# A change to a kernel

A Trainium2 kernel in raw Bass. Each change is traced through the code before it is run; then its result is given, and at the end why.

## The inputs

From the reference program:

~~~python
kernel_name = 'mk_gnn_resnorm_d1_gnn_r8_62d724'
~~~

The reference program's inputs, by name, type and shape:

~~~text
x: float32 [8192, 256]
src: int32 [131072]
dst: int32 [131072]
edge_attr_64: float32 [131072, 64]
L0_gnn_w_e: float32 [64, 256]
L0_gnn_b_e: float32 [256]
L0_gnn_w1: float32 [256, 256]
L0_gnn_b1: float32 [256]
L0_gnn_w2: float32 [256, 256]
L0_gnn_b2: float32 [256]
L0_gnn_bn1_g: float32 [256]
L0_gnn_bn1_b: float32 [256]
L0_gnn_in_w: float32 [768, 256]
L0_gnn_in_b: float32 [768]
L0_gnn_out_w: float32 [256, 256]
L0_gnn_out_b: float32 [256]
L0_gnn_bn2_g: float32 [256]
L0_gnn_bn2_b: float32 [256]
L0_gnn_m_w1: float32 [256, 512]
L0_gnn_m_b1: float32 [512]
L0_gnn_m_w2: float32 [512, 256]
L0_gnn_m_b2: float32 [256]
L0_gnn_bn3_g: float32 [256]
L0_gnn_bn3_b: float32 [256]
~~~

## The kernel

This version passes the check below. Parts that the changes do not touch are left out, as marked.

~~~python
from contextlib import ExitStack
import concourse.bass as bass
from concourse import mybir
fp32 = mybir.dt.float32
f32r = mybir.dt.float32r
i32 = mybir.dt.int32
ALU = mybir.AluOpType
ACT = mybir.ActivationFunctionType
AX = mybir.AxisListType
N, C, E, ED = 8192, 256, 131072, 64
H, NPG = 4, 32
DH = C // H
CC = C // 128
P = 128
TG = 8
GE = TG * P
NG = E // GE
PG = TG // 2
NP = NG * PG
IT = 32
GI = NG // IT
TI = GI * PG // 2
ND = NP // 2
NB = N // IT
NX = 8
NM = 8
NEA = 3
AHEAD = 3
XB = 16
XB_ROWS = N // XB // P
XB_PAIR = XB * PG + 16
SLACK = 1
BN_SCALE = 1.0 / (1.0 + 1e-5) ** 0.5
LN_EPS = 1e-5
PER = N // NG
V_INB, V_B1, V_B2, V_G1, V_A1, V_OB, V_G2, V_A2, V_MB1, V_MB2, V_G3, V_A3 = (
    0, 6, 8, 10, 12, 14, 16, 18, 20, 24, 26, 28)
NV = 30
NODE_TURNS = 13
LAST_START = ND + 3
NODE_START = [TI * (j + 2) - 1 for j in range(IT - 1)] + [LAST_START]
TURNS = LAST_START + NODE_TURNS
EA_PE = XB_PAIR // PG + 1
def nodes_in(turn):
    return [(j, turn - at) for j, at in enumerate(NODE_START) if 0 <= turn - at < NODE_TURNS]
def heads_in(turn):
    return [(i, turn - TI * i + 1) for i in range(IT) if 0 <= turn - TI * i + 1 < 2 * TI]
class Kept:
    pass
def gnn_layer(nc, t, out):
    k = Kept()
    k.t, k.out = t, out
    k.sum_dram = nc.dram_tensor("sum_dram", (N, C), fp32, kind="Internal").ap()
    k.oT_dram = nc.dram_tensor("oT_dram", (IT, P, CC, NB), fp32, kind="Internal").ap()
    k.xb_dram = nc.dram_tensor("xb_dram", (N, C), fp32, kind="Internal").ap()
    with ExitStack() as ctx:
        def sb(name, shape, dt=fp32):
            return ctx.enter_context(nc.sbuf_tensor(name, shape, dt))
        k.bank = [ctx.enter_context(nc.psum_tensor(f"bank{n}", [P, 512], fp32)) for n in range(6)]
        k.EA, k.G = k.bank[0:4], k.bank[4]
        k.both = ctx.enter_context(nc.psum_tensor("both", [P, 1024], fp32))
        k.X = [k.both[:, 0:512], k.bank[5], k.both[:, 512:1024]]
        k.aggT = sb("aggT", [P, CC, N])
        k.ident, k.iota = sb("ident", [P, P]), sb("iota", [P, P])
        k.even, k.eps = sb("even", [P, 1]), sb("eps", [P, 1])
        k.vecT = sb("vecT", [P, NV])
        k.s12 = sb("s12", [P, 8])
        k.c0, k.c3, k.mb1 = sb("c0", [P, CC]), sb("c3", [P, CC]), sb("mb1", [P, 4])
        k.fold = sb("fold", [P, CC])
        k.base_i, k.bad_i = sb("base_i", [P, P], i32), sb("bad_i", [P, 1], i32)
        k.lohi = sb("lohi", [P, 6])
        k.srcs = sb("srcs", [P, NG * TG], i32)
        k.rel = sb("rel", [P, NG, TG])
        k.we = sb("we", [P, C])
        k.be_rows, k.be_hl = sb("be_rows", [P, C]), sb("be_hl", [P, C], f32r)
        k.be_ones = sb("be_ones", [P, P], f32r)
        k.xrow = sb("xrow", [P, 2, XB_ROWS, C])
        k.iwT, k.owT = sb("iwT", [P, CC, 3 * C]), sb("owT", [P, CC, C])
        k.w1, k.w2 = sb("w1", [P, CC, C]), sb("w2", [P, CC, C])
        k.m1, k.m2 = sb("m1", [P, CC, 2 * C]), sb("m2", [P, 4, C])
        k.xg = sb("xg", [P, NX, 2 * C])
        k.ea = sb("ea", [P, NEA, 4 * P])
        k.mh, k.ml = sb("mh", [P, NM, 2 * C], f32r), sb("ml", [P, NM, 2 * C], f32r)
        k.onehot = sb("onehot", [P, 2, TG, P], f32r)
        k.agg = sb("agg", [P, C])
        k.xT = sb("xT", [P, 3, CC, NB])
        k.qT, k.kT = sb("qT", [P, CC, NB]), sb("kT", [P, CC, NB])
        k.vn = sb("vn", [P, 2, C])
        k.dif, k.probT = sb("dif", [P, 2 * H, NPG]), sb("probT", [P, 2 * H, P])
        k.ex = k.prob = k.dif
        k.mx, k.sm, k.rs = sb("mx", [P, 2 * H]), sb("sm", [P, 2 * H]), sb("rs", [P, 2 * H])
        k.oT = sb("oT", [P, 2, CC, NB])
        k.h1, k.o, k.z = sb("h1", [P, CC, NB]), sb("o", [P, CC, NB]), sb("z", [P, CC, NB])
        k.h2 = sb("h2", [P, 4, NB])
        k.xn, k.y = sb("xn", [P, 2, 2, C]), sb("y", [P, 1, 2, C])
        k.dst_g = k.h2[:, :, :].rearrange("p c n -> p (c n)").bitcast(i32)
        k.dst_p = k.oT[:, :, :, :].rearrange("p a c (g t) -> p (a c g) t", t=TG).bitcast(i32)
        k.gammas = k.xn[:, :, :, :].rearrange("p a b c -> p (a b) c")[:, 0:3, :]
        k.r = k.y[:, 0, :, :]
        k.stats, k.mv = sb("stats", [P, 2, 6]), sb("mv", [P, 2, 2])
        k.logv, k.root = sb("logv", [P, 2]), sb("root", [P, 2])
        k.rstd, k.fix = sb("rstd", [P, 2]), sb("fix", [P, 2])
        program(nc, k)
def program(nc, k):
    t, EA, G, X = k.t, k.EA, k.G, k.X
    aggT, ident, vecT, s12 = k.aggT, k.ident, k.vecT, k.s12
    xg, ea, mh, ml, onehot = k.xg, k.ea, k.mh, k.ml, k.onehot
    with ExitStack() as ctx:
        def sem(name):
            return ctx.enter_context(nc.semaphore(name))
# ... lines 111 to 122 left out
        s_bias, s_spread = sem("s_biases_made"), sem("s_base_copied")
# ... lines 124 to 129 left out
            "s_group_summed", "s_agg_copied", "s_agg_transposed", "s_agg_added"))
        s_oh = sem("s_onehot_made")
        s_pre = [sem(f"s_agg_preloaded_{n}") for n in range(2)]
        s_xT = [sem(f"s_xT_loaded_{n}") for n in range(3)]
        s_qc, s_v, s_vc = sem("s_q_k_copied"), sem("s_v"), sem("s_v_copied")
        s_sc, s_dif, s_exp, s_prob, s_soft = (sem(n) for n in (
            "s_scores", "s_scores_shifted", "s_exp", "s_probs", "s_softmax_chain"))
        s_av, s_oc = sem("s_attention_out"), sem("s_attention_out_copied")
        s_ost = [sem(f"s_oT_stored_{n}") for n in range(2)]
        s_p1, s_h1, s_p2, s_o, s_z = (sem(n) for n in ("s_w1_product", "s_h1", "s_w2_product",
                                                       "s_out_made", "s_z"))
        s_p3, s_h2, s_p4 = sem("s_m1_product"), sem("s_h2"), sem("s_m2_product")
        s_xn = [sem(f"s_x_rows_{n}") for n in range(2)]
        s_r, s_st, s_mv, s_log, s_root, s_rs, s_y = (sem(n) for n in (
            "s_row", "s_stats", "s_variance", "s_log_variance", "s_root", "s_rstd_chain", "s_y"))
        s_out = [sem(f"s_out_stored_{n}") for n in range(2)]
# ... lines 146 to 149 left out
        out_blocks = k.out.rearrange("(i b p) c -> i p b c", b=2, p=P)
        @block.sync
        def _(sp):
            def load_ea(n):
                if n >= NEA:
                    sp.wait_ge(s_prod, 2 * (n - NEA) + 2)
                sp.dma_start(ea[:, n % NEA, :], t["ea"][n, :, :]).then_inc(s_ea[n % NEA], 16)
            def load_xT(i):
                if i >= 3:
                    sp.wait_ge(s_o, i - 2)
                    sp.wait_ge(s_v, i - 2)
                sp.dma_start(k.xT[:, i % 3, :, :], t["xT"][i, :, :, :]).then_inc(s_xT[i % 3], 16)
            def preload(i):
                if i >= 2:
                    sp.wait_ge(s_pre[i % 2], 16 * (i // 2))
                sp.dma_start(aggT[:, :, i * NB:(i + 1) * NB],
                             t["xT"][i, :, :, :]).then_inc(s_pre[i % 2], 16)
# ... lines 167 to 177 left out
            def load_part(m):
                if m >= 2:
                    sp.wait_ge(s_xbst[m % 2], 16 * (m // 2))
                sp.dma_start(k.xrow[:, m % 2, :, :], x_parts[m, :, :, :]).then_inc(s_xrow[m % 2], 16)
            for m in range(2):
                load_part(m)
            for turn in range(TURNS):
# ... lines 185 to 193 left out
                    load_part(m + 1)
                if p == 3 and i + AHEAD < IT:
                    preload(i + AHEAD)
                if p == 5 and i + 1 < IT:
                    load_xT(i + 1)
                for h, step in heads_in(turn):
                    if step == 11:
                        sp.wait_ge(s_oc, h + 1)
                        sp.dma_start(k.oT_dram[h, :, :, :], k.oT[:, h % 2, :, :]
                                     ).then_inc(s_ost[h % 2], 16)
                for j, step in nodes_in(turn):
                    if step == 4:
                        if j == 0:
                            sp.wait_ge(s_scaled, 1)
                        if j >= 2:
                            sp.wait_ge(s_r, j - 1)
                        sp.dma_start(k.xn[:, j % 2, :, :], x_blocks[j, :, :, :]
                                     ).then_inc(s_xn[j % 2], 16)
                    if step == 12:
                        sp.wait_ge(s_y, j + 1)
                        sp.dma_start(out_blocks[j, :, :, :], k.y[:, 0, :, :]
                                     ).then_inc(s_out[j % 2], 16)
            def stored():
                for n in range(2):
                    sp.wait_ge(s_out[n], 16 * (IT // 2))
                    sp.wait_ge(s_ost[n], 16 * (IT // 2))
            with sp.If(sp.value_load(k.bad_i[0:1, 0:1], min_val=0, max_val=1) > 0):
                stored()
                sp.sem_inc(s_go, 1)
# ... lines 223 to 256 left out
        def _(act):
# ... lines 258 to 287 left out
            def attention(i, step):
                if step == 4:
                    if i == 0:
                        act.wait_ge(s_vec, 16)
                    biased(k.kT, X[0], vecT[:, V_INB + 2:V_INB + 4], ACT.Identity)
                    biased(k.qT, X[2], vecT[:, V_INB:V_INB + 2], ACT.Identity).then_inc(s_qc, 1)
                if step == 6:
                    act.wait_ge(s_dif, i + 1)
                    nc.scalar.activation(k.ex[:, :, :], k.dif[:, :, :], ACT.Exp,
                                         scale=DH ** -0.5).then_inc(s_exp, 1)
                if step == 9:
                    if i == IT - 1:
                        act.wait_ge(s_v, i + 1)
                    nc.scalar.copy(k.vn[:, :, :].rearrange("p b c -> p (b c)"), X[0][:, :]
                                   ).then_inc(s_vc, 1)
                if step == 11:
                    if i == IT - 1:
                        act.wait_ge(s_av, i + 1)
                    if i >= 2:
                        act.wait_ge(s_ost[i % 2], 16 * (i // 2))
                    nc.scalar.copy(k.oT[:, i % 2, :, :].rearrange("p c n -> p (c n)"), X[1][:, :]
                                   ).then_inc(s_oc, 1)
            def node(j, step):
                A, B, L, M, D = (X[1], X[1], X[1], X[2], X[2]) if j < IT - 1 else (
                    EA[0], EA[1], EA[2], EA[0], EA[1])
                if step == 1:
                    if j >= IT - 2:
                        act.wait_ge(s_p1, j + 1)
                    biased(k.h1, A, vecT[:, V_B1:V_B1 + 2], ACT.Relu).then_inc(s_h1, 1)
                if step == 5:
                    act.wait_ge(s_o, j + 1)
                    if j == 0:
                        act.wait_ge(s_bias, 1)
                    if j >= IT - 2:
                        act.wait_ge(s_p4, j)
                    for c in range(CC):
                        ins = nc.scalar.activation(k.z[:, c, :], k.o[:, c, :], ACT.Identity,
                                                   bias=k.c3[:, c:c + 1], scale=s12[:, 4 + c:5 + c])
                    ins.then_inc(s_z, 1)
                if step in (7, 8):
                    half = step - 7
                    if j >= IT - 3:
                        act.wait_ge(s_p3, 2 * j + half + 1)
                    biased(k.h2[:, 2 * half:2 * half + 2, :], (L, M)[half],
                           k.mb1[:, 2 * half:2 * half + 2], ACT.Relu).then_inc(s_h2, 1)
                if step == 11:
                    act.wait_ge(s_mv, j + 1)
                    if j >= IT - 3:
                        act.wait_ge(s_rs, 3 * j)
                    nc.scalar.activation(k.logv[:, :], k.mv[:, :, 1], ACT.Ln, bias=k.eps[:, 0:1]
                                         ).then_inc(s_log, 1)
                    act.wait_ge(s_log, j + 1)
                    nc.scalar.activation(k.root[:, :], k.logv[:, :], ACT.Exp, scale=-0.5
                                         ).then_inc(s_root, 1)
# ... lines 342 to 364 left out
        def _(dve):
            made = [0]
            def step_of(ins):
                ins.then_inc(s_own, 1)
                made[0] += 1
            def settle():
                dve.wait_ge(s_own, made[0])
# ... lines 372 to 412 left out
            settle()
            nc.vector.tensor_copy(k.bad_i[:, :], span).then_inc(s_spread, 1)
            def weights(turn):
                if turn == 1:
                    dve.wait_ge(s_gam, 16)
                    dve.wait_ge(s_ow, 16)
                    dve.wait_ge(s_w2, 16)
                    dve.wait_ge(s_m2, 16)
                    for n, (w, blocks) in enumerate(((k.w2, CC), (k.owT, CC), (k.m2, 4))):
                        ins = nc.vector.scalar_tensor_tensor(
                            w[:, :, :], w[:, :, :], BN_SCALE,
                            k.gammas[:, n:n + 1, :].to_broadcast([P, blocks, C]),
                            ALU.mult, ALU.mult)
                    ins.then_inc(s_scaled, 1)
                    dve.wait_ge(s_vec, 16)
                    for n, v in enumerate((V_G1, V_G2, V_G3)):
                        ins = nc.vector.tensor_scalar(s12[:, 2 * n:2 * n + 2], vecT[:, v:v + 2],
                                                      BN_SCALE, None, ALU.mult)
                    step_of(ins)
                if turn == 2:
                    settle()
                    nc.vector.tensor_tensor(s12[:, 6:8], s12[:, 0:2], s12[:, 2:4], ALU.add)
                    nc.vector.tensor_tensor(k.c0[:, :], s12[:, 0:2], vecT[:, V_B2:V_B2 + 2],
                                            ALU.mult)
                    nc.vector.tensor_tensor(k.fold[:, :], s12[:, 2:4], vecT[:, V_OB:V_OB + 2],
                                            ALU.mult)
                    step_of(nc.vector.tensor_tensor(k.c3[:, :], vecT[:, V_A1:V_A1 + 2],
                                                    vecT[:, V_A2:V_A2 + 2], ALU.add))
                    settle()
                    step_of(nc.vector.tensor_tensor(k.c0[:, :], k.c0[:, :], k.fold[:, :], ALU.add))
                    settle()
                    step_of(nc.vector.tensor_tensor(k.c0[:, :], k.c0[:, :], k.c3[:, :], ALU.add))
                    settle()
                    dve.wait_ge(s_fold, 1)
                    nc.vector.tensor_tensor(k.c0[:, :], k.c0[:, :], X[1][:, 0:2], ALU.add
                                            ).then_inc(s_c0, 1)
                    dve.wait_ge(s_c0, 1)
                    step_of(nc.vector.tensor_tensor(k.c3[:, :], k.c0[:, :],
                                                    vecT[:, V_MB2:V_MB2 + 2], ALU.add))
                    settle()
                    step_of(nc.vector.tensor_tensor(k.c3[:, :], k.c3[:, :], s12[:, 4:6], ALU.mult))
                    settle()
                    nc.vector.tensor_tensor(k.c3[:, :], k.c3[:, :], vecT[:, V_A3:V_A3 + 2],
                                            ALU.add)
                if turn == 3:
                    dve.wait_ge(s_mc, 1)
                    nc.vector.tensor_tensor(k.mb1[:, :], X[1][:, 4:8], vecT[:, V_MB1:V_MB1 + 4],
                                            ALU.add).then_inc(s_bias, 1)
            def low(q):
                dve.wait_ge(s_mh, q + 1)
                nc.vector.scalar_tensor_tensor(ml[:, q % NM, :], EA[q % 4][:, :], 0.0,
                                               mh[:, q % NM, :].bitcast(fp32), ALU.max,
                                               ALU.subtract).then_inc(s_ml, 1)
# ... lines 466 to 491 left out
            def attention(i, step):
                quarter = [slice(n * NPG, (n + 1) * NPG) for n in range(P // NPG)]
                scores = k.both[:, :].rearrange("p (h n) -> p h n", n=P)
                if step == 5:
                    dve.wait_ge(s_sc, i + 1)
                    for g in quarter:
                        ins = nc.vector.tensor_reduce(k.mx[g, :], scores[g, :, g], AX.X, ALU.max)
                    ins.then_inc(s_soft, 1)
                    dve.wait_ge(s_soft, 4 * i + 1)
                    for g in quarter:
                        ins = nc.vector.tensor_tensor(
                            k.dif[g, :, :], scores[g, :, g],
                            k.mx[g, :].unsqueeze(2).to_broadcast([NPG, 2 * H, NPG]), ALU.subtract)
                    ins.then_inc(s_dif, 1)
                if step == 7:
                    if i == IT - 1:
                        dve.wait_ge(s_exp, i + 1)
                    nc.vector.tensor_reduce(k.sm[:, :], k.ex[:, :, :], AX.X, ALU.add
                                            ).then_inc(s_soft, 1)
                    dve.wait_ge(s_soft, 4 * i + 2)
                    nc.vector.reciprocal(k.rs[:, :], k.sm[:, :]).then_inc(s_soft, 1)
                    dve.wait_ge(s_soft, 4 * i + 3)
                    nc.vector.tensor_tensor(k.prob[:, :, :], k.ex[:, :, :],
                                            k.rs[:, :].unsqueeze(2).to_broadcast([P, 2 * H, NPG]),
                                            ALU.mult).then_inc(s_soft, 1)
                    dve.wait_ge(s_soft, 4 * i + 4)
                    for g in quarter:
                        ins = nc.vector.transpose(k.probT[g, :, g], k.prob[g, :, :])
                    ins.then_inc(s_prob, 1)
            def node(j, step):
                B, D = (X[1], X[2]) if j < IT - 1 else (EA[1], EA[1])
                if step == 4:
                    dve.wait_ge(s_p2, j + 1)
                    if j >= IT - 2:
                        dve.wait_ge(s_p3, 2 * j)
                        dve.wait_ge(s_z, j)
                    for c in range(CC):
                        ins = nc.vector.scalar_tensor_tensor(
                            k.o[:, c, :], k.xT[:, j % 3, c, :], s12[:, 6 + c:7 + c],
                            B[:, c * NB:(c + 1) * NB], ALU.mult, ALU.add)
                    ins.then_inc(s_o, 1)
                if step == 9:
                    dve.wait_ge(s_p4, j + 1)
                    dve.wait_ge(s_xn[j % 2], 16 * (j // 2 + 1))
                    if j >= 1:
                        dve.wait_ge(s_out[(j - 1) % 2], 16 * ((j + 1) // 2))
                    nc.vector.tensor_tensor(k.r[:, :, :].rearrange("p b c -> p (b c)"), D[:, :],
                                            k.xn[:, j % 2, :, :].rearrange("p b c -> p (b c)"),
                                            ALU.add).then_inc(s_r, 1)
                if step == 10:
                    dve.wait_ge(s_r, j + 1)
                    for b in range(2):
                        ins = nc.vector.bn_stats(k.stats[:, b, :], k.r[:, b, :])
                    ins.then_inc(s_st, 1)
                    dve.wait_ge(s_st, j + 1)
                    for b in range(2):
                        ins = nc.vector.bn_aggr(k.mv[:, b, :], k.stats[:, b, :])
                    ins.then_inc(s_mv, 1)
                if step == 11:
                    var = k.mv[:, :, 1]
                    dve.wait_ge(s_root, j + 1)
                    nc.vector.scalar_tensor_tensor(k.fix[:, :], k.root[:, :], -0.5, k.root[:, :],
                                                   ALU.mult, ALU.mult).then_inc(s_rs, 1)
                    dve.wait_ge(s_rs, 3 * j + 1)
                    nc.vector.scalar_tensor_tensor(k.fix[:, :], var, LN_EPS, k.fix[:, :],
                                                   ALU.add, ALU.mult).then_inc(s_rs, 1)
                    dve.wait_ge(s_rs, 3 * j + 2)
                    nc.vector.scalar_tensor_tensor(k.rstd[:, :], k.fix[:, :], 1.5, k.root[:, :],
                                                   ALU.add, ALU.mult).then_inc(s_rs, 1)
                    dve.wait_ge(s_rs, 3 * j + 3)
                    for b in range(2):
                        ins = nc.vector.tensor_scalar(k.y[:, 0, b, :], k.r[:, b, :],
                                                      k.mv[:, b, 0:1], k.rstd[:, b:b + 1],
                                                      ALU.subtract, ALU.mult)
                    ins.then_inc(s_y, 1)
            add_be(0)
            make_onehot(0)
            for turn in range(TURNS):
# ... lines 570 to 578 left out
                for q in (a, b):
                    if q < NP:
                        low(q)
                if turn < TI:
                    weights(turn)
                for i, step in heads_in(turn):
                    attention(i, step)
                for j, step in nodes_in(turn):
# ... lines 587 to 589 left out
                general_vector(nc, k, g, dve)
        @block.tensor
        def _(pe):
            def product(to, blocks, stationary, moving, start=True, stop=True):
                for c in range(blocks):
                    ins = nc.tensor.matmul(to, stationary(c), moving(c),
                                           start=start and c == 0, stop=stop and c == blocks - 1)
                return ins
            pe.wait_ge(s_ident, 2)
            for b in EA:
# ... lines 600 to 629 left out
            def sum_group(n):
                if n == NG - 1:
                    pe.wait_ge(s_ml, NP)
                    pe.wait_ge(s_added, n)
                else:
                    pe.wait_ge(s_oh, n + 2)
                for tile in range(TG):
                    q, two = PG * n + tile // 2, tile % 2
                    for half in (mh, ml):
                        ins = nc.tensor.matmul(G[:, 0:C], onehot[:, n % 2, tile, :],
                                               half[:, q % NM, two * C:(two + 1) * C],
                                               start=tile == 0 and half is mh,
                                               stop=tile == TG - 1 and half is ml)
                ins.then_inc(s_seg, 1)
            def transpose_agg(n):
                pe.wait_ge(s_agg, n + 1)
                for c in range(CC):
                    ins = nc.tensor.transpose(G[:, c * P:(c + 1) * P],
                                              k.agg[:, c * P:(c + 1) * P], ident[:, :])
                ins.then_inc(s_aggT, 1)
            def weights(turn):
                if turn == 2:
                    pe.wait_ge(s_scaled, 1)
                    pe.wait_ge(s_vec, 16)
                    for b in range(CC):
                        ins = product(X[1][:, b:b + 1], CC,
                                      lambda c: k.owT[:, c, b * P:(b + 1) * P],
                                      lambda c: vecT[:, V_INB + 4 + c:V_INB + 5 + c])
                    ins.then_inc(s_fold, 1)
                if turn == 3:
                    pe.wait_ge(s_c0, 1)
                    pe.wait_ge(s_m1, 16)
                    for b in range(4):
                        ins = product(X[1][:, 4 + b:5 + b], CC,
                                      lambda c: k.m1[:, c, b * P:(b + 1) * P],
                                      lambda c: k.c0[:, c:c + 1])
                    ins.then_inc(s_mc, 1)
            def attention(i, step):
                xT = k.xT[:, i % 3, :, :]
                if step in (2, 3):
                    if step == 2:
                        pe.wait_ge(s_xT[i % 3], 16 * (i // 3 + 1))
                    if step == 3 and i >= 3:
                        pe.wait_ge(s_r, i - 2)
                    for n, b in ((1, 0),) if step == 2 else ((1, 1), (0, 0), (0, 1)):
                        if i == 0 and step == 2:
                            pe.wait_ge(s_in, 16)
                            pe.wait_ge(s_spread, 1)
                        if i >= 1 and step == 2:
                            pe.wait_ge(s_vc, i)
                        o = n * C + b * P
                        product((X[2], X[0])[n][:, b * NB:(b + 1) * NB], CC,
                                lambda c: k.iwT[:, c, o:o + P], lambda c: xT[:, c, :])
                if step == 5:
                    pe.wait_ge(s_qc, i + 1)
                    for b in range(2):
                        row = slice(b * P, (b + 1) * P)
                        for h in range(H):
                            at, c = DH * (h % 2), h // 2
                            col = (2 * b + c) * P
                            ins = nc.tensor.matmul(X[2 * (h % 2)][:, col:col + P],
                                                   k.qT[at:at + DH, c, row], k.kT[at:at + DH, c, row],
                                                   start=True, stop=True)
                    ins.then_inc(s_sc, 1)
                if step in (7, 8):
                    b = step - 7
                    if b == 0:
                        pe.wait_ge(s_dif, i + 1)
                    ins = product(X[0][:, b * C:(b + 1) * C], CC,
                                  lambda c: xT[:, c, b * P:(b + 1) * P],
                                  lambda c: k.iwT[:, c, 2 * C:3 * C])
                    if b == 1:
                        ins.then_inc(s_v, 1)
                if step == 10:
                    if i == IT - 1:
                        pe.wait_ge(s_prob, i + 1)
                    if i >= 1:
                        pe.wait_ge(s_h1, i)
                    pe.wait_ge(s_vc, i + 1)
                    for b in range(2):
                        for h in range(H):
                            at, col = DH * (h % 2), h // 2 * NB + b * P
                            ins = nc.tensor.matmul(X[1][at:at + DH, col:col + P],
                                                   k.vn[:, b, h * DH:(h + 1) * DH],
                                                   k.probT[:, H * (h % 2) + 2 * b + h // 2, :],
                                                   start=True, stop=True)
                    ins.then_inc(s_av, 1)
            def node(j, step):
                A, B, L, M, D = (X[1], X[1], X[1], X[2], X[2]) if j < IT - 1 else (
                    EA[0], EA[1], EA[2], EA[0], EA[1])
                if step == 0:
                    if j == 0:
                        pe.wait_ge(s_w1, 16)
                    if j >= 1:
                        pe.wait_ge(s_h2, 2 * min(j, IT - 2) - 1)
                    pe.wait_ge(s_added, min(GI * (j + 1) + SLACK, NG))
                    for b in range(CC):
                        ins = product(A[:, b * NB:(b + 1) * NB], CC,
                                      lambda c: k.w1[:, c, b * P:(b + 1) * P],
                                      lambda c: aggT[:, c, j * NB:(j + 1) * NB])
                    ins.then_inc(s_p1, 1)
                if step == 4:
                    if j >= IT - 2:
                        pe.wait_ge(s_h1, j + 1)
                    pe.wait_ge(s_oc, min(j + 2, IT))
                    for b in range(CC):
                        to = B[:, b * NB:(b + 1) * NB]
                        product(to, CC, lambda c: k.owT[:, c, b * P:(b + 1) * P],
                                lambda c: k.oT[:, j % 2, c, :], stop=False)
                        ins = product(to, CC, lambda c: k.w2[:, c, b * P:(b + 1) * P],
                                      lambda c: k.h1[:, c, :], start=False)
                    ins.then_inc(s_p2, 1)
                if step in (6, 7):
                    half = step - 6
                    if half == 0:
                        pe.wait_ge(s_o, j + 1)
                    if j >= IT - 2 and half == 1:
                        pe.wait_ge(s_r, IT - 2)
                        pe.wait_ge(s_dif, IT)
                    for b in range(2):
                        col = (2 * half + b) * P
                        ins = product((L, M)[half][:, b * NB:(b + 1) * NB], CC,
                                      lambda c: k.m1[:, c, col:col + P], lambda c: k.o[:, c, :])
                    ins.then_inc(s_p3, 1)
                if step == 9:
                    if j >= IT - 3:
                        pe.wait_ge(s_z, j + 1)
                    pe.wait_ge(s_h2, 2 * j + 2)
                    for b in range(2):
                        row = slice(b * P, (b + 1) * P)
                        to = D[:, b * C:(b + 1) * C]
                        product(to, 4, lambda c: k.h2[:, c, row], lambda c: k.m2[:, c, :],
                                stop=False)
                        for c in range(CC):
                            ins = nc.tensor.matmul(to[:, c * P:(c + 1) * P], k.z[:, c, row],
                                                   ident[:, :], start=False, stop=c == CC - 1)
                    ins.then_inc(s_p4, 1)
            for turn in range(TURNS):
                if turn < ND:
                    products(turn)
                if turn % 2 == 1 and 3 <= turn <= 2 * NG + 1:
                    sum_group(turn // 2 - 1)
                if turn % 2 == 0 and 4 <= turn < 2 * NG + 4:
                    transpose_agg(turn // 2 - 2)
                if turn < TI:
                    weights(turn)
                for i, step in heads_in(turn):
                    attention(i, step)
                for j, step in nodes_in(turn):
# ... lines 779 to 782 left out
class General:
    TILES, BLOCKS = E // P, N // P
# ... lines 785 to 791 left out
        self.turn, self.block, self.blockT, self.placed, self.wl = (sem(n) for n in (
            "s_general_turn", "s_block_loaded", "s_block_transposed", "s_block_placed",
            "s_we_rows"))
        self.nl, self.p1, self.h1, self.p2, self.o, self.z = (sem(n) for n in (
            "s_g_loaded", "s_g_w1", "s_g_h1", "s_g_w2", "s_g_out", "s_g_z"))
        self.p3, self.h2, self.p4, self.norm, self.y, self.out = (sem(n) for n in (
            "s_g_m1", "s_g_h2", "s_g_m2", "s_g_norm", "s_g_y", "s_g_stored"))
# ... lines 799 to 807 left out
        b.dst_f, b.to_f, b.earlier = (rows[:, 4, n:n + 1] for n in range(3))
# ... lines 809 to 821 left out
        for to, of in ((b.src_i, t["src"]), (b.dst_i, t["dst"])):
# ... lines 823 to 830 left out
    out_blocks = k.out.rearrange("(i b p) c -> i p b c", b=2, p=P)
# ... lines 832 to 866 left out
    b, X = General.buffers(k), k.X
# ... lines 868 to 892 left out
    b, X, bank = General.buffers(k), k.X, k.bank
# ... lines 894 to 967 left out
    b, X, bank, ident = General.buffers(k), k.X, k.bank, k.ident
# ... lines 969 to 986 left out
    def product(to, blocks, stationary, moving, start=True, stop=True):
        for c in range(blocks):
            ins = nc.tensor.matmul(to, stationary(c), moving(c), start=start and c == 0,
                                   stop=stop and c == blocks - 1)
        return ins
# ... lines 992 to 1026 left out
def kernel(**inputs):
# ... lines 1028 to 1055 left out
    for name, a in laid.items():
        a = np.ascontiguousarray(a)
        arrays[f"in_{name}_dram"] = a
        t[name] = nc.dram_tensor(f"in_{name}_dram", a.shape, _mybir.dt.from_np(a.dtype),
                                 kind="ExternalInput").ap()
    out = nc.dram_tensor("out_0_dram", (N, C), fp32, kind="ExternalOutput").ap()
# ... lines 1062 to 1065 left out
~~~

## The check

Each version is built for the chip and then run in the instruction-level simulator with its race detector on. The run must end, and the outputs must be finite and agree with the reference within bounds. A version can fail by a data race, a semaphore race, a deadlock, NaN or inf, wrong values, a read of memory that it has not written, or a refusal by the build. The simulator fills memory that was never written with NaN and refuses most reads of bytes that still belong to an earlier tile. The race detector takes semaphore waits and drains, with what follows from them, as order. Queue order serves between TensorE's matmuls and transposes, except in the row-tile case below; on another engine it does not order a compute instruction's write after an earlier compute instruction's read, whatever the distance. It also counts as data races, when nothing orders them, two engines on one PSUM bank and 32-partition quadrant, reads included; two matmuls from different row tiles of one tiling mode into one bank and quadrant; and two Pool instructions in which different Q7 cores both read or both write the same 16 partitions, the cores being counted from each operand's start partition. A wait on an engine's compute instruction covers its earlier compute instructions. Most reads of SBUF or PSUM bytes last written under another tensor's name are refused, padding included.

## Change 1, to the kernel above

~~~diff
--- before.py
+++ after.py
@@ -37,14 +37,29 @@
     0, 6, 8, 10, 12, 14, 16, 18, 20, 24, 26, 28)
 NV = 30
 NODE_TURNS = 13
-LAST_START = ND + 3
-NODE_START = [TI * (j + 2) - 1 for j in range(IT - 1)] + [LAST_START]
-TURNS = LAST_START + NODE_TURNS
+LAST = {
+    ND - 3: ((IT - 2, 0),),
+    ND - 2: ((IT - 2, 1),),
+    ND - 1: ((IT - 2, 4),),
+    ND: ((IT - 2, 5), (IT - 2, 6), (IT - 2, 7), (IT - 2, 8)),
+    ND + 1: ((IT - 2, 14),),
+    ND + 2: ((IT - 1, 3), (IT - 1, 0), (IT - 1, 1), (IT - 2, 9), (IT - 1, 4), (IT - 2, 10),
+             (IT - 1, 5), (IT - 2, 11), (IT - 2, 12), (IT - 1, 6), (IT - 1, 7), (IT - 1, 8),
+             (IT - 1, 9), (IT - 1, 10), (IT - 1, 11), (IT - 1, 12)),
+}
+TURNS = ND + 3
+NXT, NOT = 4, 3
+FIRST = ((2, 3), (4,), (5,), (6, 12), (7, 9), (10,), (11,))
+SCALE_TURN, FOLD_TURN, BIAS_TURN = 9, 11, 12
 EA_PE = XB_PAIR // PG + 1
 def nodes_in(turn):
-    return [(j, turn - at) for j, at in enumerate(NODE_START) if 0 <= turn - at < NODE_TURNS]
+    steps = [(j, turn - TI * (j + 2) + 3) for j in range(IT - 2)]
+    return [(j, step) for j, step in steps if 0 <= step < NODE_TURNS] + list(LAST.get(turn, ()))
 def heads_in(turn):
-    return [(i, turn - TI * i + 1) for i in range(IT) if 0 <= turn - TI * i + 1 < 2 * TI]
+    first = [(i, step) for i in range(2) if 0 <= turn - 4 * i < len(FIRST)
+             for step in FIRST[turn - 4 * i]]
+    steps = [(i, turn - TI * i + 11) for i in range(2, IT)]
+    return first + [(i, step) for i, step in steps if 0 <= step < 12]
 class Kept:
     pass
 def gnn_layer(nc, t, out):
@@ -83,18 +98,20 @@
         k.mh, k.ml = sb("mh", [P, NM, 2 * C], f32r), sb("ml", [P, NM, 2 * C], f32r)
         k.onehot = sb("onehot", [P, 2, TG, P], f32r)
         k.agg = sb("agg", [P, C])
-        k.xT = sb("xT", [P, 3, CC, NB])
+        k.xT = sb("xT", [P, NXT, CC, NB])
         k.qT, k.kT = sb("qT", [P, CC, NB]), sb("kT", [P, CC, NB])
         k.vn = sb("vn", [P, 2, C])
         k.dif, k.probT = sb("dif", [P, 2 * H, NPG]), sb("probT", [P, 2 * H, P])
         k.ex = k.prob = k.dif
         k.mx, k.sm, k.rs = sb("mx", [P, 2 * H]), sb("sm", [P, 2 * H]), sb("rs", [P, 2 * H])
-        k.oT = sb("oT", [P, 2, CC, NB])
-        k.h1, k.o, k.z = sb("h1", [P, CC, NB]), sb("o", [P, CC, NB]), sb("z", [P, CC, NB])
+        k.oT = sb("oT", [P, NOT, CC, NB])
+        k.h1, k.z = sb("h1", [P, CC, NB]), sb("z", [P, CC, NB])
+        k.o = k.h1
         k.h2 = sb("h2", [P, 4, NB])
-        k.xn, k.y = sb("xn", [P, 2, 2, C]), sb("y", [P, 1, 2, C])
+        k.xn = sb("xn", [P, 2, 2, C])
+        k.y = k.xn
         k.dst_g = k.h2[:, :, :].rearrange("p c n -> p (c n)").bitcast(i32)
-        k.dst_p = k.oT[:, :, :, :].rearrange("p a c (g t) -> p (a c g) t", t=TG).bitcast(i32)
+        k.dst_p = k.oT[:, 0:2, :, :].rearrange("p a c (g t) -> p (a c g) t", t=TG).bitcast(i32)
         k.gammas = k.xn[:, :, :, :].rearrange("p a b c -> p (a b) c")[:, 0:3, :]
         k.r = k.y[:, 0, :, :]
         k.stats, k.mv = sb("stats", [P, 2, 6]), sb("mv", [P, 2, 2])
@@ -130,12 +147,12 @@
             "s_group_summed", "s_agg_copied", "s_agg_transposed", "s_agg_added"))
         s_oh = sem("s_onehot_made")
         s_pre = [sem(f"s_agg_preloaded_{n}") for n in range(2)]
-        s_xT = [sem(f"s_xT_loaded_{n}") for n in range(3)]
+        s_xT = [sem(f"s_xT_loaded_{n}") for n in range(NXT)]
         s_qc, s_v, s_vc = sem("s_q_k_copied"), sem("s_v"), sem("s_v_copied")
         s_sc, s_dif, s_exp, s_prob, s_soft = (sem(n) for n in (
             "s_scores", "s_scores_shifted", "s_exp", "s_probs", "s_softmax_chain"))
         s_av, s_oc = sem("s_attention_out"), sem("s_attention_out_copied")
-        s_ost = [sem(f"s_oT_stored_{n}") for n in range(2)]
+        s_ost = [sem(f"s_oT_stored_{n}") for n in range(NOT)]
         s_p1, s_h1, s_p2, s_o, s_z = (sem(n) for n in ("s_w1_product", "s_h1", "s_w2_product",
                                                        "s_out_made", "s_z"))
         s_p3, s_h2, s_p4 = sem("s_m1_product"), sem("s_h2"), sem("s_m2_product")
@@ -155,10 +172,11 @@
                     sp.wait_ge(s_prod, 2 * (n - NEA) + 2)
                 sp.dma_start(ea[:, n % NEA, :], t["ea"][n, :, :]).then_inc(s_ea[n % NEA], 16)
             def load_xT(i):
-                if i >= 3:
-                    sp.wait_ge(s_o, i - 2)
-                    sp.wait_ge(s_v, i - 2)
-                sp.dma_start(k.xT[:, i % 3, :, :], t["xT"][i, :, :, :]).then_inc(s_xT[i % 3], 16)
+                if i >= NXT:
+                    sp.wait_ge(s_o, i - NXT + 1)
+                    sp.wait_ge(s_v, i - NXT + 1)
+                sp.dma_start(k.xT[:, i % NXT, :, :], t["xT"][i, :, :, :]
+                             ).then_inc(s_xT[i % NXT], 16)
             def preload(i):
                 if i >= 2:
                     sp.wait_ge(s_pre[i % 2], 16 * (i // 2))
@@ -194,29 +212,32 @@
                     load_part(m + 1)
                 if p == 3 and i + AHEAD < IT:
                     preload(i + AHEAD)
-                if p == 5 and i + 1 < IT:
-                    load_xT(i + 1)
+                if turn == 0:
+                    load_xT(1)
+                if p == 3 and i + 2 < IT:
+                    load_xT(i + 2)
                 for h, step in heads_in(turn):
                     if step == 11:
                         sp.wait_ge(s_oc, h + 1)
-                        sp.dma_start(k.oT_dram[h, :, :, :], k.oT[:, h % 2, :, :]
-                                     ).then_inc(s_ost[h % 2], 16)
+                        sp.dma_start(k.oT_dram[h, :, :, :], k.oT[:, h % NOT, :, :]
+                                     ).then_inc(s_ost[h % NOT], 16)
                 for j, step in nodes_in(turn):
                     if step == 4:
                         if j == 0:
                             sp.wait_ge(s_scaled, 1)
                         if j >= 2:
-                            sp.wait_ge(s_r, j - 1)
+                            sp.wait_ge(s_out[j % 2], 16 * (j // 2))
                         sp.dma_start(k.xn[:, j % 2, :, :], x_blocks[j, :, :, :]
                                      ).then_inc(s_xn[j % 2], 16)
                     if step == 12:
                         sp.wait_ge(s_y, j + 1)
-                        sp.dma_start(out_blocks[j, :, :, :], k.y[:, 0, :, :]
+                        sp.dma_start(out_blocks[j, :, :, :], k.y[:, j % 2, :, :]
                                      ).then_inc(s_out[j % 2], 16)
             def stored():
                 for n in range(2):
                     sp.wait_ge(s_out[n], 16 * (IT // 2))
-                    sp.wait_ge(s_ost[n], 16 * (IT // 2))
+                for n in range(NOT):
+                    sp.wait_ge(s_ost[n], 16 * ((IT - n + NOT - 1) // NOT))
             with sp.If(sp.value_load(k.bad_i[0:1, 0:1], min_val=0, max_val=1) > 0):
                 stored()
                 sp.sem_inc(s_go, 1)
@@ -298,14 +319,15 @@
                 if step == 9:
                     if i == IT - 1:
                         act.wait_ge(s_v, i + 1)
-                    nc.scalar.copy(k.vn[:, :, :].rearrange("p b c -> p (b c)"), X[0][:, :]
+                    nc.scalar.copy(k.vn[:, :, :].rearrange("p b c -> p (b c)"),
+                                   X[1 if i < 2 else 0][:, :]
                                    ).then_inc(s_vc, 1)
                 if step == 11:
                     if i == IT - 1:
                         act.wait_ge(s_av, i + 1)
-                    if i >= 2:
-                        act.wait_ge(s_ost[i % 2], 16 * (i // 2))
-                    nc.scalar.copy(k.oT[:, i % 2, :, :].rearrange("p c n -> p (c n)"), X[1][:, :]
+                    if i >= NOT:
+                        act.wait_ge(s_ost[i % NOT], 16 * (i // NOT))
+                    nc.scalar.copy(k.oT[:, i % NOT, :, :].rearrange("p c n -> p (c n)"), X[1][:, :]
                                    ).then_inc(s_oc, 1)
             def node(j, step):
                 A, B, L, M, D = (X[1], X[1], X[1], X[2], X[2]) if j < IT - 1 else (
@@ -413,7 +435,7 @@
             settle()
             nc.vector.tensor_copy(k.bad_i[:, :], span).then_inc(s_spread, 1)
             def weights(turn):
-                if turn == 1:
+                if turn == SCALE_TURN:
                     dve.wait_ge(s_gam, 16)
                     dve.wait_ge(s_ow, 16)
                     dve.wait_ge(s_w2, 16)
@@ -429,7 +451,7 @@
                         ins = nc.vector.tensor_scalar(s12[:, 2 * n:2 * n + 2], vecT[:, v:v + 2],
                                                       BN_SCALE, None, ALU.mult)
                     step_of(ins)
-                if turn == 2:
+                if turn == FOLD_TURN:
                     settle()
                     nc.vector.tensor_tensor(s12[:, 6:8], s12[:, 0:2], s12[:, 2:4], ALU.add)
                     nc.vector.tensor_tensor(k.c0[:, :], s12[:, 0:2], vecT[:, V_B2:V_B2 + 2],
@@ -454,7 +476,7 @@
                     settle()
                     nc.vector.tensor_tensor(k.c3[:, :], k.c3[:, :], vecT[:, V_A3:V_A3 + 2],
                                             ALU.add)
-                if turn == 3:
+                if turn == BIAS_TURN:
                     dve.wait_ge(s_mc, 1)
                     nc.vector.tensor_tensor(k.mb1[:, :], X[1][:, 4:8], vecT[:, V_MB1:V_MB1 + 4],
                                             ALU.add).then_inc(s_bias, 1)
@@ -520,6 +542,7 @@
                     ins.then_inc(s_prob, 1)
             def node(j, step):
                 B, D = (X[1], X[2]) if j < IT - 1 else (EA[1], EA[1])
+                row = k.y[:, j % 2, :, :]
                 if step == 4:
                     dve.wait_ge(s_p2, j + 1)
                     if j >= IT - 2:
@@ -527,21 +550,18 @@
                         dve.wait_ge(s_z, j)
                     for c in range(CC):
                         ins = nc.vector.scalar_tensor_tensor(
-                            k.o[:, c, :], k.xT[:, j % 3, c, :], s12[:, 6 + c:7 + c],
+                            k.o[:, c, :], k.xT[:, j % NXT, c, :], s12[:, 6 + c:7 + c],
                             B[:, c * NB:(c + 1) * NB], ALU.mult, ALU.add)
                     ins.then_inc(s_o, 1)
                 if step == 9:
                     dve.wait_ge(s_p4, j + 1)
                     dve.wait_ge(s_xn[j % 2], 16 * (j // 2 + 1))
-                    if j >= 1:
-                        dve.wait_ge(s_out[(j - 1) % 2], 16 * ((j + 1) // 2))
-                    nc.vector.tensor_tensor(k.r[:, :, :].rearrange("p b c -> p (b c)"), D[:, :],
-                                            k.xn[:, j % 2, :, :].rearrange("p b c -> p (b c)"),
-                                            ALU.add).then_inc(s_r, 1)
+                    nc.vector.tensor_tensor(row.rearrange("p b c -> p (b c)"), D[:, :],
+                                            row.rearrange("p b c -> p (b c)"), ALU.add).then_inc(s_r, 1)
                 if step == 10:
                     dve.wait_ge(s_r, j + 1)
                     for b in range(2):
-                        ins = nc.vector.bn_stats(k.stats[:, b, :], k.r[:, b, :])
+                        ins = nc.vector.bn_stats(k.stats[:, b, :], row[:, b, :])
                     ins.then_inc(s_st, 1)
                     dve.wait_ge(s_st, j + 1)
                     for b in range(2):
@@ -560,7 +580,7 @@
                                                    ALU.add, ALU.mult).then_inc(s_rs, 1)
                     dve.wait_ge(s_rs, 3 * j + 3)
                     for b in range(2):
-                        ins = nc.vector.tensor_scalar(k.y[:, 0, b, :], k.r[:, b, :],
+                        ins = nc.vector.tensor_scalar(row[:, b, :], row[:, b, :],
                                                       k.mv[:, b, 0:1], k.rstd[:, b:b + 1],
                                                       ALU.subtract, ALU.mult)
                     ins.then_inc(s_y, 1)
@@ -579,8 +599,7 @@
                 for q in (a, b):
                     if q < NP:
                         low(q)
-                if turn < TI:
-                    weights(turn)
+                weights(turn)
                 for i, step in heads_in(turn):
                     attention(i, step)
                 for j, step in nodes_in(turn):
@@ -648,7 +667,7 @@
                                               k.agg[:, c * P:(c + 1) * P], ident[:, :])
                 ins.then_inc(s_aggT, 1)
             def weights(turn):
-                if turn == 2:
+                if turn == FOLD_TURN:
                     pe.wait_ge(s_scaled, 1)
                     pe.wait_ge(s_vec, 16)
                     for b in range(CC):
@@ -656,7 +675,7 @@
                                       lambda c: k.owT[:, c, b * P:(b + 1) * P],
                                       lambda c: vecT[:, V_INB + 4 + c:V_INB + 5 + c])
                     ins.then_inc(s_fold, 1)
-                if turn == 3:
+                if turn == BIAS_TURN:
                     pe.wait_ge(s_c0, 1)
                     pe.wait_ge(s_m1, 16)
                     for b in range(4):
@@ -665,17 +684,19 @@
                                       lambda c: k.c0[:, c:c + 1])
                     ins.then_inc(s_mc, 1)
             def attention(i, step):
-                xT = k.xT[:, i % 3, :, :]
+                xT = k.xT[:, i % NXT, :, :]
                 if step in (2, 3):
                     if step == 2:
-                        pe.wait_ge(s_xT[i % 3], 16 * (i // 3 + 1))
-                    if step == 3 and i >= 3:
-                        pe.wait_ge(s_r, i - 2)
+                        pe.wait_ge(s_xT[i % NXT], 16 * (i // NXT + 1))
+                    if step == 3 and i >= 4:
+                        pe.wait_ge(s_r, i - 3)
                     for n, b in ((1, 0),) if step == 2 else ((1, 1), (0, 0), (0, 1)):
                         if i == 0 and step == 2:
                             pe.wait_ge(s_in, 16)
                             pe.wait_ge(s_spread, 1)
-                        if i >= 1 and step == 2:
+                        if i in (1, 2) and step == 2:
+                            pe.wait_ge(s_dif, i)
+                        if i >= 3 and step == 2:
                             pe.wait_ge(s_vc, i)
                         o = n * C + b * P
                         product((X[2], X[0])[n][:, b * NB:(b + 1) * NB], CC,
@@ -691,7 +712,7 @@
                                                    k.qT[at:at + DH, c, row], k.kT[at:at + DH, c, row],
                                                    start=True, stop=True)
                     ins.then_inc(s_sc, 1)
-                if step in (7, 8):
+                if step in (7, 8) and i >= 2:
                     b = step - 7
                     if b == 0:
                         pe.wait_ge(s_dif, i + 1)
@@ -700,11 +721,19 @@
                                   lambda c: k.iwT[:, c, 2 * C:3 * C])
                     if b == 1:
                         ins.then_inc(s_v, 1)
+                if step == 12:
+                    if i == 1:
+                        pe.wait_ge(s_oc, 1)
+                    for b in range(2):
+                        ins = product(X[1][:, b * C:(b + 1) * C], CC,
+                                      lambda c: xT[:, c, b * P:(b + 1) * P],
+                                      lambda c: k.iwT[:, c, 2 * C:3 * C])
+                    ins.then_inc(s_v, 1)
                 if step == 10:
-                    if i == IT - 1:
+                    if i < 2:
                         pe.wait_ge(s_prob, i + 1)
-                    if i >= 1:
-                        pe.wait_ge(s_h1, i)
+                    else:
+                        pe.wait_ge(s_h1, i - 1)
                     pe.wait_ge(s_vc, i + 1)
                     for b in range(2):
                         for h in range(H):
@@ -720,6 +749,7 @@
                 if step == 0:
                     if j == 0:
                         pe.wait_ge(s_w1, 16)
+                        pe.wait_ge(s_bias, 1)
                     if j >= 1:
                         pe.wait_ge(s_h2, 2 * min(j, IT - 2) - 1)
                     pe.wait_ge(s_added, min(GI * (j + 1) + SLACK, NG))
@@ -728,16 +758,35 @@
                                       lambda c: k.w1[:, c, b * P:(b + 1) * P],
                                       lambda c: aggT[:, c, j * NB:(j + 1) * NB])
                     ins.then_inc(s_p1, 1)
+                def from_attention(b):
+                    product(B[:, b * NB:(b + 1) * NB], CC,
+                            lambda c: k.owT[:, c, b * P:(b + 1) * P],
+                            lambda c: k.oT[:, j % NOT, c, :], stop=False)
+                def from_edges(b):
+                    return product(B[:, b * NB:(b + 1) * NB], CC,
+                                   lambda c: k.w2[:, c, b * P:(b + 1) * P],
+                                   lambda c: k.h1[:, c, :], start=False)
+                def second_layer(b):
+                    row = slice(b * P, (b + 1) * P)
+                    to = D[:, b * C:(b + 1) * C]
+                    product(to, 4, lambda c: k.h2[:, c, row], lambda c: k.m2[:, c, :], stop=False)
+                    for c in range(CC):
+                        ins = nc.tensor.matmul(to[:, c * P:(c + 1) * P], k.z[:, c, row],
+                                               ident[:, :], start=False, stop=c == CC - 1)
+                    return ins
+                if step == 3 and j == IT - 1:
+                    pe.wait_ge(s_oc, IT)
+                    for b in range(CC):
+                        from_attention(b)
                 if step == 4:
                     if j >= IT - 2:
                         pe.wait_ge(s_h1, j + 1)
-                    pe.wait_ge(s_oc, min(j + 2, IT))
+                    if j < IT - 1:
+                        pe.wait_ge(s_oc, min(j + 3, IT))
                     for b in range(CC):
-                        to = B[:, b * NB:(b + 1) * NB]
-                        product(to, CC, lambda c: k.owT[:, c, b * P:(b + 1) * P],
-                                lambda c: k.oT[:, j % 2, c, :], stop=False)
-                        ins = product(to, CC, lambda c: k.w2[:, c, b * P:(b + 1) * P],
-                                      lambda c: k.h1[:, c, :], start=False)
+                        if j < IT - 1:
+                            from_attention(b)
+                        ins = from_edges(b)
                     ins.then_inc(s_p2, 1)
                 if step in (6, 7):
                     half = step - 6
@@ -745,25 +794,18 @@
                         pe.wait_ge(s_o, j + 1)
                     if j >= IT - 2 and half == 1:
                         pe.wait_ge(s_r, IT - 2)
-                        pe.wait_ge(s_dif, IT)
                     for b in range(2):
                         col = (2 * half + b) * P
                         ins = product((L, M)[half][:, b * NB:(b + 1) * NB], CC,
                                       lambda c: k.m1[:, c, col:col + P], lambda c: k.o[:, c, :])
                     ins.then_inc(s_p3, 1)
-                if step == 9:
+                if step == 14 or step == 9 and j != IT - 2:
                     if j >= IT - 3:
                         pe.wait_ge(s_z, j + 1)
                     pe.wait_ge(s_h2, 2 * j + 2)
-                    for b in range(2):
-                        row = slice(b * P, (b + 1) * P)
-                        to = D[:, b * C:(b + 1) * C]
-                        product(to, 4, lambda c: k.h2[:, c, row], lambda c: k.m2[:, c, :],
-                                stop=False)
-                        for c in range(CC):
-                            ins = nc.tensor.matmul(to[:, c * P:(c + 1) * P], k.z[:, c, row],
-                                                   ident[:, :], start=False, stop=c == CC - 1)
-                    ins.then_inc(s_p4, 1)
+                    second_layer(0)
+                if step == 9:
+                    second_layer(1).then_inc(s_p4, 1)
             for turn in range(TURNS):
                 if turn < ND:
                     products(turn)
@@ -771,8 +813,7 @@
                     sum_group(turn // 2 - 1)
                 if turn % 2 == 0 and 4 <= turn < 2 * NG + 4:
                     transpose_agg(turn // 2 - 2)
-                if turn < TI:
-                    weights(turn)
+                weights(turn)
                 for i, step in heads_in(turn):
                     attention(i, step)
                 for j, step in nodes_in(turn):
~~~

### Trace

1. Hunks in order.
   - Turn tables: `LAST`, `FIRST`, `nodes_in`, `heads_in`, `TURNS = ND + 3`, weight turns 9, 11, 12.
   - Buffers: `xT` 4 slots, `oT` 3 slots, `k.o = k.h1`, `k.y = k.xn`, `dst_p` on `oT[:, 0:2]`.
   - Semaphore lists `s_xT`, `s_ost` grow.
   - SP: xT loads earlier; xn load waits `s_out`; stores by `j % 2`; final `s_ost` counts.
   - ACT: `vn` from X[1] for i < 2; oT slot by `NOT`.
   - DVE: in-place `row`; the `s_out` wait in step 9 is removed.
   - PE: new waits for heads; step 12; `from_attention`, `from_edges`, `second_layer`; steps 3 and 14; the `s_dif` wait of step 7 is removed.

2. Numbers. NG=128, NP=512, TI=8, ND=256, TURNS=259. Node j ≤ 29 has step s at turn 8j+13+s. Head i ≥ 2 has step s at turn 8i-11+s. Head 0 occupies turns 0 to 6, head 1 turns 4 to 10. Nodes 30 and 31 occupy turns 253 to 258. Space: xT +2048 bytes, oT +2048, o -2048, y -2048 per partition, so the sum is unchanged.

3. Are the xT slots safe? `load_xT(4)` comes at turn 19 and waits `s_o` ≥ 1 and `s_v` ≥ 1; node 0 step 4 is at turn 17. Load n is at turn 8n-13, node n-4 step 4 at 8n-15, head n step 2 at 8n-9. Node j reads `j % NXT` and head i waits `16 * (i // NXT + 1)`. The waits on `s_o` and `s_v` close the slot reuse.

4. Are the oT slots safe? Head i writes slot i%3 at turn 8i after `s_ost[i % NOT]` ≥ 16*(i//3). Node i-3 read that slot on PE at turn 8i-7. Final counts are 11, 11, 10 stores, and `(IT - n + NOT - 1) // NOT` gives 11, 11, 10. PE reads are ordered with ACT only through left-out per-turn waits, which are not guessed at.

5. xn and y in one buffer. Load j waits `s_out[j % 2]` ≥ 16*(j//2): for j=31 that is 240, 15 odd stores, the last being node 29 at turn 257. For j=30 it is also 240, the last store being node 28 at turn 249. The first load waits `s_scaled`, which covers the gamma reads. The removed `s_out` wait also kept `bn_aggr` of j from overwriting `mv` under `tensor_scalar` of j-1. Now `dve.wait_ge(s_r, j + 1)` waits on a later DVE instruction and so covers those reads.

6. h1 and o in one buffer. DVE writes o after `s_p2`, behind PE's h1 reads. The next h1 write must follow PE steps 6 and 7 and ACT's own read for z. PE's step 0 of j+1 waits `s_h2` ≥ 2j+1, which covers z of j, and stands behind steps 6 and 7 of j. ACT waits `s_p1` explicitly only for j ≥ 30; earlier nodes rest on left-out waits. For j=31, PE's step 14 of node 30 waited `s_z` ≥ 31, and ACT waits `s_p1` ≥ 32. Closed at the tail.

7. The first heads. Head 0: k and q in X[0] and X[2], V in X[1] at turn 3, copied at turn 4, attention output at turn 5 behind `s_vc` and `s_prob`. Head 1 step 2 waits `s_dif` ≥ 1; its step 12 waits `s_oc` ≥ 1 before X[1] is rewritten; head 2 step 2 waits `s_dif` ≥ 2. Those banks close.

8. Does the moved fold collide in X[1]? Head 1 step 11 makes ACT read X[1] at turn 10. PE's `weights(11)` writes `X[1][:, b:b + 1]` after `s_scaled` (DVE, turn 9) and `s_vec`. No printed wait on `s_oc` ≥ 2 stands there. Turn 11 also runs `products` and `sum_group(4)`, whose wait is `s_oh` ≥ 6. Whether `products` or `make_onehot` brings in ACT's turn 10 copy lies in left-out lines. This stays a possible PSUM race. The bias product is guarded by `s_c0`, and node 0 by `s_bias`.

9. Does turn 258 hang? PE order: 31.3, 31.0, 30.9, 31.4, 31.6, 31.7, 31.9. ACT's 31.5 waits `s_p4` ≥ 31 (30.9) and `s_o` ≥ 32. DVE does 30.9, 31.4, 30.10, 30.11; its 31.4 needs `s_p2` 32, `s_p3` 62, `s_z` 31. ACT's 30.11 needs `s_mv` 31 from DVE 30.10, and DVE 30.11 then needs `s_root` 31. No cycle is seen. `s_added` 128 depends on left-out `add_agg`.

10. Removed waits and X[2] at the tail. PE's head 31 step 7 (turn 244) already waited `s_dif` ≥ 32. Node 30 step 7 keeps `s_r` ≥ 30. EA banks reused by node 31 are free because `sum_group(127)` at turn 257 waits `s_ml` ≥ 512. For node 30, `second_layer(0)` finishes its sums before `second_layer(1)` restarts the bank, so splitting it loses nothing.

11. Does splitting the second product keep its sums? For j < 31 the order is `from_attention(b)`, `from_edges(b)` for each b, so one group ends before the next opens. For j=31, step 3 runs `for b in range(CC): from_attention(b)`.
   - B is `EA[1]`, one 2 KiB bank of 512 fp32 columns.
   - `from_attention(0)` starts with start=True and fills columns 0 to 255, setting their bits.
   - `from_attention(1)` starts with start=True on columns 256 to 511. Per the Trainium skill's PSUM page, the first matmul's clear takes the whole bank on every quadrant written; all 128 partitions are written. The bits of columns 0 to 255 are now clear, with their data left in place.

12. Step 4 then runs `from_edges(0)` with `start=False`. The same page says that a matmul without the flag overwrites where the bit is clear. Its c=0 matmul therefore replaces the attention sum in columns 0 to 255, and c=1 adds to that. `from_edges(1)` finds its bits set and adds correctly. No other PE write to EA[1] comes between: step 0 uses EA[0], and 30.9 uses X[2].

13. Consequence. For the last 256 nodes, channels 0 to 127 of `k.o` lack the owT product. `o` feeds `z` and the m1 product, then the layer norm and the output rows 7936 to 8191. Everything stays finite, and the chip raises no error for it. A whole attention term missing from half the channels should exceed the bounds.

14. Ranking. By the PSUM page, the overwritten partial sum of node 31 is certain on every schedule and rests on printed lines. The X[1] fold against head 1's copy could be a race reported earlier, but depends on unseen waits. Forecast: the run ends with finite, wrong values.

Verdict before the run: it gives wrong values (chance of passing: 4 in 100).

### Result

The version failed with a data race.

~~~text
PsumBankConflict: PSUM bank conflict (core 0): PE WRITE(bank5) and the earlier Activation READ(bank5) both use PSUM bank 5, partitions 0-31, and nothing orders them: the earlier instruction is Activation instruction #78 and engine PE is only synchronized with Activation instructions through #75.
Prior Instruction I-4602 : ACT TensorCopy out=[dt.float32@oT_set+512:[[1536, 128], [1, 512]]] in=[dt.float32@bank5_set:[[512, 128], [1, 512]]]  update:S[s_attention_out_copied]++1
Current Instruction I-13131 :  PE Matmult wait:S[s_vectors_loaded]>=16 out=[dt.float32@bank5_set:[[512, 128], [1, 1]]] in=[dt.float32@vecT_set+4:[[30, 128], [1, 1]], dt.float32@owT_set:[[512, 128], [1, 128]]] start_tensor_calc=True stop_tensor_calc=False tile_size=(128, 128) tile_position=(0, 0) 
~~~

## Trying a fix

Step 8's fault: Activation #78, `oT_set+512`, is head 1's copy from `bank5`, or X[1]; PE knows Activation only through #75. The fold at `FOLD_TURN` must wait for `s_oc` 2. Steps 11 and 12 hold too: `from_attention(1)` must not restart `EA[1]` for node 31.

~~~diff
--- before.py
+++ after.py
@@ -670,4 +670,5 @@
                 if turn == FOLD_TURN:
                     pe.wait_ge(s_scaled, 1)
+                    pe.wait_ge(s_oc, 2)
                     pe.wait_ge(s_vec, 16)
                     for b in range(CC):
@@ -762,5 +763,6 @@
                     product(B[:, b * NB:(b + 1) * NB], CC,
                             lambda c: k.owT[:, c, b * P:(b + 1) * P],
-                            lambda c: k.oT[:, j % NOT, c, :], stop=False)
+                            lambda c: k.oT[:, j % NOT, c, :],
+                            start=b == 0 or j < IT - 1, stop=False)
                 def from_edges(b):
                     return product(B[:, b * NB:(b + 1) * NB], CC,
~~~

ACT makes the second `s_oc` increment at turn 10, so PE's wait at turn 11 orders the copy and should close no cycle. In `EA[1]`, the start of b=0 clears the whole bank; b=1 then overwrites its own clear columns, and both edge products accumulate. No space or count changes. Left-out waits for slot reuse, and `s_added` reaching 128 in turn 258, remain the risk; a pass is likelier than not. Chance of passing: 77 in 100.

The patched version stopped with an error in the simulator.

~~~text
RuntimeError: I-19152: start=False matmul into bank1 outside an open accumulation group in that PSUM bank (none started, already stopped, or the data belongs to another group): missing start=True?
~~~

### A second try, on top of the first

The race on `bank5` is not reported again, but the first try's `EA[1]` patch fell short: the run now stops at a `start=False` matmul into `bank1`, which is `EA[1]`. For node 31 that patch left only b=0 to start a group. Its start opens columns 0 to 255, while b=1 writes columns 256 to 511, where no group of its own is open; also, `from_edges(0)` stops before `from_edges(1)` adds. The message names no line, so it is likely one of these two. Restoring the start alone brings back the lost sum. In this try each half is to own an open group until its edge product, hence its own bank. `EA[3]` serves: no node 31 product uses it, and `s_ml` at `NP` already freed it. The DVE read must follow; both early attention products remain.

~~~diff
--- before.py
+++ after.py
@@ -552,5 +552,6 @@
                         ins = nc.vector.scalar_tensor_tensor(
                             k.o[:, c, :], k.xT[:, j % NXT, c, :], s12[:, 6 + c:7 + c],
-                            B[:, c * NB:(c + 1) * NB], ALU.mult, ALU.add)
+                            (EA[3] if j == IT - 1 and c == 1 else B)[:, c * NB:(c + 1) * NB],
+                            ALU.mult, ALU.add)
                     ins.then_inc(s_o, 1)
                 if step == 9:
@@ -761,10 +762,10 @@
                     ins.then_inc(s_p1, 1)
                 def from_attention(b):
-                    product(B[:, b * NB:(b + 1) * NB], CC,
+                    product((EA[3] if j == IT - 1 and b == 1 else B)[:, b * NB:(b + 1) * NB], CC,
                             lambda c: k.owT[:, c, b * P:(b + 1) * P],
                             lambda c: k.oT[:, j % NOT, c, :],
-                            start=b == 0 or j < IT - 1, stop=False)
+                            stop=False)
                 def from_edges(b):
-                    return product(B[:, b * NB:(b + 1) * NB], CC,
+                    return product((EA[3] if j == IT - 1 and b == 1 else B)[:, b * NB:(b + 1) * NB], CC,
                                    lambda c: k.w2[:, c, b * P:(b + 1) * P],
                                    lambda c: k.h1[:, c, :], start=False)
~~~

Node 31's two halves now start in `EA[1]` and `EA[3]`, so neither clears or stops the other's group. `s_p2` still orders both DVE reads, and `s_o` orders the later reuse of `EA[1]`. PSUM space is unchanged, and `s_ml` at 512 covers the old readers of `EA[3]`. The remaining risk is a race in slot reuse that rests on left-out waits. The stop came late, at node 31, which makes a pass likely. Chance of passing: 86 in 100.

The patched version passed the check.

The pass confirms the order in bank5 and separate groups in `EA[1]` and `EA[3]`; neither hunk was tested alone, and the version was not run on a chip. Both faults are cured, with both early products kept; `EA[3]` is spent for it. "hence its own bank" is too strong: one bank serves if `from_attention(1)` follows `from_edges(0)`. "brings back the lost sum" means that the sum is lost again.

## Why change 1 failed

The deciding rule is the checker's: two engines on one bank and quadrant need an order. The Trainium skill's PSUM page agrees for the chip, where overlap raises `PSUM_COLLISION` and gives wrong reads; a fold that runs early would also replace columns 0 and 1 before the copy. Before the change, the fold at turn 2 preceded the first attention copy out of that bank, at turn 10.

The second rule is that page's too: a start clears the bits of its whole bank in the quadrants written. Earlier, each attention product was followed at once by its edge product, so no sum was open when the next began. By that rule the first try's flags would add up right on a chip; what stopped it is the simulator's own rule, by which this `start=False` matmul needed an open group there.

The trace in hindsight. Step 8 found the exact pair but stopped at "possible", and step 14 ranked it below a value fault at the tail. The printed code said more: the fold lists its own waits, `s_scaled` and `s_vec`; PE's only earlier printed `s_oc` wait is for 1, in head 1's step 12; the next, in node 0's step 4, comes at turn 17. Left-out waits could still have ordered the pair; the message shows that they did not. Unless they did, this fault had to come first, since the fold comes at turn 11 and the other fault at turn 258.

Step 4 is wrong that PE's `oT` reads are ordered with ACT only through left-out waits. Before head i's copy at turn 8i, ACT's step 5 of node i-3, at turn 8i-6, waits `s_o` ≥ i-2, and DVE posts that only after `s_p2` from PE's step 4 of the same node. Printed lines close that slot.

Steps 11 and 12 are sound by the PSUM page, but no run had that fault with the race gone. The patched version meets the page's rule and the simulator's, as each half of node 31's split product has a bank to itself.

To carry over. When a change moves a PSUM writer to a later turn, find the latest access that each other engine now makes to that bank and quadrant before it, and require an order that rests on the completion of that access or of a later instruction that covers it. When it splits a sum in two, check that no other group starts in that bank and quadrant between the parts.
